# A change to a kernel

A Trainium2 kernel in raw Bass. Each change is traced through the code before it is run; then its result is given, and at the end why.

## The inputs

From the reference program:

~~~python
kernel_name = 'mk_recurrent_d1_jaxref_r4_871e61'
~~~

The reference program's inputs, by name, type and shape:

~~~text
L0_attn_x: float32 [4, 2048, 256]
L0_attn_Wq: float32 [256, 256]
L0_attn_bq: float32 [256]
L0_attn_lnq_g: float32 [256]
L0_attn_lnq_b: float32 [256]
L0_attn_Wk: float32 [256, 256]
L0_attn_bk: float32 [256]
L0_attn_lnk_g: float32 [256]
L0_attn_lnk_b: float32 [256]
L0_attn_Wv: float32 [256, 256]
L0_attn_bv: float32 [256]
L0_attn_lnv_g: float32 [256]
L0_attn_lnv_b: float32 [256]
L0_attn_Wphi_q: float32 [256, 256]
L0_attn_bphi_q: float32 [256]
L0_attn_Wphi_k: float32 [256, 256]
L0_attn_bphi_k: float32 [256]
L0_attn_lna_g: float32 [256]
L0_attn_lna_b: float32 [256]
L0_attn_W1: float32 [256, 1024]
L0_attn_b1: float32 [1024]
L0_attn_W2: float32 [1024, 256]
L0_attn_b2: float32 [256]
L0_attn_gamma: float32 []
L0_attn_conv_w: float32 [256, 16, 5]
L0_attn_conv_b: float32 [256]
L0_ffn_ln1_weight: float32 [256]
L0_ffn_ln1_bias: float32 [256]
L0_ffn_ln2_weight: float32 [256]
L0_ffn_ln2_bias: float32 [256]
L0_ffn_qkv_weight: float32 [384, 256]
L0_ffn_proj_weight: float32 [256, 256]
L0_ffn_router_weight: float32 [16, 256]
L0_ffn_moe_w1: float32 [16, 512, 256]
L0_ffn_moe_w2: float32 [16, 256, 512]
~~~

## The kernel

This version passes the check below. Parts that the changes do not touch are left out, as marked.

~~~python
from contextlib import ExitStack
import concourse.bass as bass
from concourse import mybir
F32 = mybir.dt.float32
F32R = mybir.dt.float32r
BF16 = mybir.dt.bfloat16
I32 = mybir.dt.int32
U32 = mybir.dt.uint32
ALU = mybir.AluOpType
ACT = mybir.ActivationFunctionType
AX_X = mybir.AxisListType.X
P = 128
S, NB, E = 4, 2048, 256
HALVES = E // P
T = S * NB
TILES = T // P
BT = NB // P
H, D = 16, 16
KVH, REP = 4, 4
QKV = E + 2 * KVH * D
# ... lines 21 to 27 left out
GROUP = 4
# ... lines 29 to 75 left out
        mm = pe.matmul(dst, lo, mhi, start=False, stop=end)
    return mm
def build(nc, a, out):
    nc.disable_value_cache = True
    ctx = ExitStack()
    with ctx:
# ... lines 82 to 85 left out
        bank = [ctx.enter_context(nc.psum_tensor(f"bank{i}", [P, 512], F32)) for i in range(8)]
# ... lines 87 to 93 left out
        ident = sb("ident", [P, P])
        one_rows = sb("one_rows", [P, P], F32R)
        ROW_Q, ROW_V, ROW_PHIK, ROW_CONV, ROW_OUT, ROW_QKV, ROWS = 0, 512, 768, 1024, 1280, 1536, 1536 + QKV
        brow2 = sb("brow2", [P, ROWS], F32R)
# ... lines 98 to 108 left out
        wconv = sb("wconv", [P, HALVES, 5, P])
# ... lines 110 to 122 left out
        earlier = sb("earlier", [TILES, TILES], BF16, into=front_only)
# ... lines 124 to 132 left out
        with ExitStack() as own:
# ... lines 134 to 151 left out
            with nc.Block() as block:
                @block.gpsimd
                def _(pool):
                    pool.memset(wconv[:], 0.0).then_inc(conv_blank, 1)
                    pool.memset(brow2[:].bitcast(F32), 0.0).then_inc(rows_blank, 1)
# ... lines 157 to 160 left out
                    for t in (ident, diag, headmask, headmask_t, tri, earlier, ones_f, ones_b):
                        step(pool.memset(t[:], 1.0))
                    step(pool.memset(neg_half[:], -0.5))
                    step(pool.affine_select(out=ident[:], in_=ident[:], compare_op=ALU.is_equal, fill=0.0,
# ... lines 165 to 184 left out
                    step(pool.tensor_scalar(wconv[:], wconv[:], gamma[:, 0:1], None, ALU.mult))
                    for j in range(HALVES):
                        step(pool.tensor_tensor(wconv[:, j, 2], wconv[:, j, 2], ident[:], ALU.add))
# ... lines 188 to 194 left out
                def _(sp):
# ... lines 196 to 213 left out
                    for g in range(H):
                        c = D * (g % 8)
                        sp.dma_start(wconv[c:c + D, g // 8, :, c:c + D], a["conv_t"][g]).then_inc(conv_in, 16)
# ... lines 217 to 220 left out
                    sp.dma_start(brow2[0:1, :].bitcast(F32), brow_hi[:].bitcast(F32)).then_inc(row_two, 16)
                    sp.dma_start(brow2[1:2, :].bitcast(F32), brow_lo[:].bitcast(F32)).then_inc(row_two, 16)
# ... lines 223 to 225 left out
                def _(act):
# ... lines 227 to 238 left out
                    step(act.activation(w2_s[0][:], w2[:], ACT.Copy))
                    act.activation(wa_s[0][:], wa[:], ACT.Copy).then_inc(wa_high, 1)
                    act.wait_ge(sums_made, 1)
                    for j in range(HALVES):
                        step(act.activation(w1[:, j], w1[:, j], ACT.Copy, scale=lna[:, 0, j:j + 1]))
                    step(act.activation(w1_s[0][:], w1[:], ACT.Copy))
# ... lines 245 to 263 left out
                def _(dve):
# ... lines 265 to 271 left out
                    step(dve.tensor_copy(one_rows[:], ones_f[:]))
# ... lines 273 to 278 left out
                    step(dve.tensor_scalar(brow[:, ROW_CONV:ROW_CONV + E], extra[:, E:2 * E], gamma[0:1, 0:1], None, ALU.mult))
# ... lines 280 to 292 left out
        with ExitStack() as own:
# ... lines 294 to 342 left out
            with nc.Block() as block:
# ... lines 344 to 403 left out
                def _(act):
                    def turn(t0):
                        t = t0.back(2)
                        if exists(t, BT):
# ... lines 408 to 410 left out
                            for j in range(HALVES):
                                act.activation(attt[:, j], bank[2 + j][:], ACT.Copy).then_inc(attt_made, 1)
                        t = t0.back(3)
                        if exists(t, BT):
# ... lines 415 to 417 left out
                            for j in range(HALVES):
                                act.activation(ln2t[:, j], bank[2 + j][:], ACT.Copy).then_inc(ln2t_made, 1)
                        t = t0
                        if exists(t, BT):
# ... lines 422 to 424 left out
                            for s in range(S):
                                act.activation(xn[t.odd][:, s], x[t.odd][:, s], ACT.Identity,
                                               bias=norm[t.odd][:, 1, s:s + 1], scale=norm[t.odd][:, 0, s:s + 1]).then_inc(xn_made, 1)
# ... lines 428 to 431 left out
                            for s in range(S):
                                act.activation(xn1[:, s], xn[t.odd][:, s], ACT.Copy,
                                               scale=norm[t.odd][:, 2, s:s + 1]).then_inc(xn1_made, 1)
                        t = t0
                        if exists(t, BT):
# ... lines 437 to 439 left out
                            for j in range(HALVES):
                                act.activation(xnt[:, j], bank[j][:], ACT.Copy).then_inc(xnt_made, 1)
# ... lines 442 to 450 left out
                        if exists(t, BT):
# ... lines 452 to 454 left out
                            for k in range(2):
                                act.activation(after[t.odd][:, 2 * k:2 * k + 2].rearrange("p s e -> p (s e)"), bank[6 + k][:],
                                               ACT.Copy).then_inc(after_made, 1)
# ... lines 458 to 461 left out
                            for s in range(S):
                                act.activation(ln2[t.odd][:, s], sums_of(s), ACT.Identity,
                                               bias=norm2[t.odd][:, 1, s:s + 1], scale=norm2[t.odd][:, 0, s:s + 1]).then_inc(ln2_made, 1)
                        t = t0
                        if exists(t, BT):
                            if later(t, 2):
                                act.wait_ge(mha_step, t.n * MHA - MHA)
                            for s in range(S):
                                act.wait_ge(qkv_done, t.n * S + s + 1)
                                act.activation(qkv[t.odd][:, s], bank[4 + s % 2][:, 0:QKV], ACT.Copy).then_inc(qkv_made, 1)
                    turns(act, BT, 3, turn, 5)
                @block.tensor
                def _(pe):
                    def turned(src, banks, done):
                        for j in range(HALVES):
                            for s in range(S):
                                last = pe.transpose(banks[j][:, s * P:(s + 1) * P], src[:, s, j * P:(j + 1) * P], ident[:])
                        last.then_inc(done, 1)
                    def turn(t0):
                        t = t0.back(2)
                        if exists(t, BT):
# ... lines 483 to 488 left out
                            for k in range(2):
                                pe.matmul(bank[6 + k][:], ident[:], xn[t.odd][:, 2 * k:2 * k + 2].rearrange("p s e -> p (s e)"),
# ... lines 491 to 525 left out
                        if exists(t, BT):
                            pe.wait_ge(xnt_made, t.n * 2 + 2)
                            for s in range(S):
# ... lines 529 to 532 left out
                                pe.matmul(bank[4 + s % 2][:, 0:QKV], one_rows[:], brow2[:, ROW_QKV:], start=True, stop=False)
# ... lines 534 to 539 left out
                def _(dve):
                    dve.memset(score[:], -1e30).then_inc(masked_out, 1)
                    dve.wait_ge(masked_out, 1)
                    def moments(src, tmp, dst, done_stats, done, t):
                        if later(t, 1):
                            dve.wait_ge(done, t.n * S)
                        for s in range(S):
                            dve.bn_stats(tmp[:, s], src[s]).then_inc(done_stats, 1)
# ... lines 548 to 639 left out
        with ExitStack() as own:
# ... lines 641 to 643 left out
            before = sb("before", [TILES, TILES, NX], BF16, own)
# ... lines 645 to 651 left out
            with nc.Block() as block:
# ... lines 653 to 667 left out
                def _(dve):
# ... lines 669 to 678 left out
                    for k in range(2):
                        for half in range(2):
                            part = slice(half * 32, half * 32 + 32)
                            mul = dve.tensor_tensor(place[:, part], bank[1 + half][:].rearrange("p (t e) -> p t e", e=NX),
                                                    hot[k][:, part], ALU.mult)
# ... lines 684 to 703 left out
        tq_plus, nd_done, attn_step, attn_turned, attnt_made = (
            sem("tq_plus"), sem("nd_done"), sem("attn_step"), sem("attn_turned"), sem("attnt_made"))
        conv_done, c_stats, c_mv, c_norm, an_made, res_step = (
            sem("conv_done"), sem("c_stats"), sem("c_mv"), sem("c_norm"), sem("an_made"), sem("res_step"))
        an_turned, ant_made, up_done, gel_made, down_done, s_made = (
            sem("an_turned"), sem("ant_made"), sem("up_done"), sem("gel_made"), sem("down_done"), sem("s_made"))
        s_out = [sem("s_out0"), sem("s_out1")]
        lt_in, scattered, where_made = [sem("lt_in0"), sem("lt_in1")], [sem("scattered0"), sem("scattered1")], sem("where_made")
        ant_high, gel_split = sem("ant_high"), sem("gel_split")
# ... lines 713 to 716 left out
        PAIR = 2
        PAIRS_A = BT // PAIR
        SCATTERS, RING = TILES // 2, 3
# ... lines 720 to 726 left out
        def attend(first, scatters):
            JOBS = SCATTERS if scatters else 2 * BT
            with ExitStack() as mem:
# ... lines 730 to 738 left out
                gel_s = [mine(f"gel_{w}", [P, MLP // P, PAIR * P], F32R) for w in ("hi", "lo")]
# ... lines 740 to 746 left out
                attnt = knt
# ... lines 748 to 764 left out
                an = [tk[:, 6 + p] for p in range(2)]
                gained = tk[:, 8]
                cstats = mine("cstats", [P, 6])
                cmv = [mine(f"cmv{p}", [P, 2]) for p in range(2)]
                cnorm = [mine(f"cnorm{p}", [P, 4]) for p in range(2)]
                ant_s = [[mine(f"ant_{w}{p}", [P, HALVES, PAIR * P], F32R) for w in ("hi", "lo")] for p in range(2)]
                sout = [mine(f"sout{p}", [P, E]) for p in range(2)]
                where = mine("where", [P, JOBS, 2], I32)
                if scatters:
                    lt = [mine(f"lt{p}", [P, E]) for p in range(2)]
                else:
                    picked = [mine(f"job_picked{p}", [P, 2, E]) for p in range(RING)]
                    job_after, job_s, job_x = ([mine(f"job_{w}{p}", [P, E]) for p in range(RING)] for w in ("after", "s", "x"))
                ring = 2 if scatters else RING
                def jobs_early(i):
                    if not scatters:
# ... lines 781 to 790 stand in the diff
                    return h * (JOBS * each) + (j + 1) * each
                def count_of(h, j, each):
                    of_ring = (JOBS - j % ring + ring - 1) // ring
                    return h * (of_ring * each) + (j // ring + 1) * each
                def ring_before(h, j, each):
                    if j >= ring:
                        return count_of(h, j - ring, each)
                    p = j % ring
                    of_ring = (JOBS - p + ring - 1) // ring
                    return h * (of_ring * each)
                def made_before(h, j):
                    if j >= ring:
                        return count(h, j - ring, 1)
                    p = j % ring
                    return h * JOBS - (JOBS - 1 - range(p, JOBS, ring)[-1])
                def tile_of(h, j):
                    if scatters:
                        return bass.ds(h * JOBS + j, 1)
# ... lines 809 to 811 left out
                with nc.Block() as block:
                    @block.sync
                    def _(sp):
# ... lines 815 to 817 left out
                        if not scatters:
                            for q in job_out:
                                sp.sem_inc(q, 16)
                        with sp.Fori(0, 2) as h:
                            b = h + first
                            def next_x():
                                hold(sp, alpha_turned, b + 1, sp_passed)
                                for g in range(2):
                                    sp.dma_start(xa[g], x_groups[:, bass.ds(h * (-GROUPS) + ((first + 1) * GROUPS + g), 1)]
                                                 .rearrange("p a i e -> p (a i) e")).then_inc(ax_in[g], 16)
# ... lines 828 to 830 left out
                            def load(j):
                                p = j % 2
                                if scatters:
# ... lines 834 to 837 left out
                                p = j % RING
                                hold(sp, job_made, made_before(h, j) + JOBS_AHEAD, sp_passed)
                                hold(sp, job_out[p], ring_before(h, j, 16) + 16, sp_passed)
                                for dst, src in ((job_after, after_d), (job_x, a["x"])):
                                    sp.dma_start(dst[p][:], tiles(src, h, j)).then_inc(job_in[p], 16)
                                if j < BT:
                                    sp.dma_start(job_s[p][:], tiles(s_d, h, j)).then_inc(job_s_in[p], 16)
                            def store(j):
                                hold(sp, job_made, count(h, j, 1) + JOBS_AHEAD, sp_passed)
                                sp.dma_start(tiles(out, h, j), job_x[j % RING][:]).then_inc(job_out[j % RING], 16)
                            def store_s(i):
                                hold(sp, s_made, b * BT + i + 1, sp_passed)
                                sp.dma_start(s_d.rearrange("(t p) e -> p t e", p=P)[:, bass.ds(b * BT + i, 1)]
                                             .rearrange("p a e -> p (a e)"), sout[i % 2][:]).then_inc(s_out[i % 2], 16)
                            load(0)
                            load(1)
# ... lines 854 to 868 stand in the diff
                                    store(j)
                                    if j + RING < JOBS:
                                        load(j + RING)
                                    if j == 3:
                                        load_x(3)
                                    if j == BT - 1:
                                        next_x()
                            for q in scattered if scatters else ():
                                hold(sp, q, count_of(h, JOBS - 1, 32), sp_passed)
                            for q in s_out if scatters else ():
                                hold(sp, q, b * (BT // 2 * 16) + (BT // 2 * 16 + 16), sp_passed)
                        if not scatters:
                            for p, q in enumerate(job_out):
                                sp.wait_ge(q, 32 * ((JOBS - p + RING - 1) // RING) + 16)
                        for g in range(2):
                            sp.wait_ge(ax_in[g], (first // 2 + 1) * 80)
                        for q in s_out if scatters else ():
                            sp.wait_ge(q, 16 * (first + 2) * BT // 2 + 16)
                    @block.gpsimd
                    def _(pool):
# ... lines 889 to 895 left out
                        with pool.Fori(0, 2) as h:
# ... lines 897 to 901 left out
                            def job(j):
                                p = j % ring
                                if scatters:
                                    hold(pool, lt_in[p], count_of(h, j, 16), pool_passed)
                                else:
                                    hold(pool, job_made, made_before(h, j) + JOBS_AHEAD, pool_passed)
                                for k in range(2):
                                    rows = bass.IndirectOffsetOnAxis(where[:, j, k:k + 1], axis=0)
                                    if scatters:
                                        pool.indirect_dma_start(buf_d, rows, lt[p][:], None, bounds_check=SLOTS - 1,
                                                                oob_is_err=False).then_inc(scattered[p], 16)
                                    else:
                                        pool.indirect_dma_start(picked[p][:, k], None, h2_d, rows).then_inc(picked_in[p], 16)
                            if scatters:
                                pool.tensor_copy(where[:], to_row[:, bass.ds(h * JOBS, JOBS)]).then_inc(where_made, 1)
                            else:
                                pool.tensor_copy(where[:, 0:BT], from_row[:, bass.ds(h * BT, BT)])
                                pool.tensor_copy(where[:, BT:JOBS], from_row[:, bass.ds(h * BT + 2 * BT, BT)]).then_inc(where_made, 1)
                            hold(pool, where_made, b + 1, pool_passed)
                            norm_x(0)
                            for i in range(BT + 2):
                                if 1 <= i <= BT:
                                    k = i - 1
                                    hold(pool, aq_mv, b * (3 * BT) + 3 * k + 3, pool_passed)
                                    inverse_root([qnorm[k % 2][:, r] for r in range(4)], [qmv[k % 2][:, :, r] for r in range(2)],
                                                 Chain(pool, aq_norm, b * (4 * BT) + 4 * k, pool_passed))
                                if i % GROUP == 0 and i // GROUP + 1 < GROUPS:
# ... lines 929 to 934 stand in the diff
                                             Chain(pool, c_norm, b * (4 * BT) + 4 * i, pool_passed))
                                if scatters:
                                    for j in jobs_late(i):
                                        job(j)
                                elif i >= 2:
                                    job(own(i - 2))
                                step = Chain(pool, res_step, b * (2 * BT) + 2 * i)
                                pool.wait_ge(an_made, b * BT + i + 1)
                                step(pool.tensor_tensor(gained, an[i % 2], ga_row[:], ALU.mult))
                                step(pool.tensor_tensor(xnb[:, i], xnb[:, i], gained, ALU.add))
                            if scatters:
                                for q in scattered:
                                    hold(pool, q, count_of(h, JOBS - 1, 32), pool_passed)
                            else:
                                job(own(BT - 2))
                                job(own(BT - 1))
                                for p, q in enumerate(picked_in):
                                    hold(pool, q, count_of(h, range(p, JOBS, RING)[-1], 32), pool_passed)
                            pool.wait_ge(s_made, b * BT + BT)
                    @block.scalar
                    def _(act):
                        with act.Fori(0, 2) as h:
                            b = h + first
                            def silu(jobs):
                                for j in () if scatters else jobs:
                                    act.wait_ge(job_mixed, count(h, j, 1))
                                    act.activation(picked[j % RING][:, 1], picked[j % RING][:, 0], ACT.Tanh, scale=0.5).then_inc(job_silu, 1)
                            def norm_x(i):
# ... lines 963 to 965 left out
                                act.activation(xnb[:, i], xa[g % 2][:, k], ACT.Identity,
                                               bias=xnorm[g % 2][:, 1, k:k + 1], scale=xnorm[g % 2][:, 0, k:k + 1]).then_inc(axn_made, 1)
                            for i in range(GROUP):
                                norm_x(i)
                            for i in range(BT + 4):
                                if i < BT:
# ... lines 972 to 974 left out
                                    act.activation(xtile[i % 2][0].rearrange("p j c -> p (j c)"), bank[0][:, 0:E], ACT.Copy).then_inc(xt_high, 1)
# ... lines 976 to 979 left out
                                if 0 <= k < BT:
# ... lines 981 to 986 left out
                                    for r in range(3):
# ... lines 988 to 992 left out
                                        act.activation(dst, src, ACT.Identity, bias=n[:, 1, r:r + 1],
                                                       scale=n[:, 0, r:r + 1]).then_inc(qkvn_made, 1)
                                k = i - 3
                                if 0 <= k < BT:
                                    act.wait_ge(qkt_done, b * BT + k + 1)
                                    act.wait_ge(kt_made, b * BT + k + 1)
                                    for j in range(HALVES):
                                        act.activation(tq[:, j, k * P:(k + 1) * P],
                                                       bank[6][:, j * P:(j + 1) * P], ACT.Identity,
# ... lines 1002 to 1006 left out
                            def phi_q(g):
                                act.wait_ge(phiq_done, b * (2 * GROUPS) + 2 * g + 2)
                                for j in range(HALVES):
                                    act.activation(tq[:, j, g * GROUP * P:(g + 1) * GROUP * P], bank[PHI_BANKS[g][j]][:], ACT.Tanh,
                                                   bias=phiq_bias[:, j:j + 1]).then_inc(tq_made, 1)
                            phi_q(0)
                            act.wait_ge(max_step, b * MAXS + MAXS)
                            for c in range(4):
                                act.activation(alpha_t[:, c * 512:(c + 1) * 512], bank[2 + c][0:H, :], ACT.Exp, bias=small[:, 8:9],
                                               accum_out=small[:, 10 + c:11 + c]).then_inc(alpha_exp, 1)
                            act.activation(small[:, 14:15], small[:, 9:10], ACT.Exp).then_inc(alpha_exp, 1)
                            phi_q(1)
                            act.wait_ge(alpha_turned, b + 1)
                            act.activation(alpha[:].rearrange("p i h -> p (i h)"), bank[2][:, 0:BT * H], ACT.Copy).then_inc(alpha_made, 1)
                            phi_q(2)
                            phi_q(3)
                            def norm_attention(k):
                                act.wait_ge(c_norm, b * (4 * BT) + 4 * k + 4)
# ... lines 1025 to 1037 stand in the diff
                                    if k == 0:
# ... lines 1039 to 1045 stand in the diff
                                    if r == 0 and g >= 2:
# ... lines 1047 to 1065 stand in the diff
                    @block.tensor
                    def _(pe):
                        with pe.Fori(0, 2) as h:
                            b = h + first
                            for i in range(BT + 4):
                                if i < BT:
                                    pe.wait_ge(axn_made, b * BT + i + 1)
                                    if i >= 1:
                                        pe.wait_ge(xt_made, b * BT + i)
                                    for j in range(HALVES):
                                        mm = pe.transpose(bank[0][:, j * P:(j + 1) * P], xnb[:, i, j * P:(j + 1) * P], ident[:])
                                    mm.then_inc(xt_done, 1)
                                k = i - 1
                                if 0 <= k < BT:
                                    pe.wait_ge(xt_made, b * BT + k + 1)
                                    if k >= 2:
                                        pe.wait_ge(qkvn_made, b * (3 * BT) + 3 * (k - 1))
                                    qk_bank, v_bank = bank[2 + 2 * (k % 2)], bank[3 + 2 * (k % 2)]
                                    for dst, c, width in ((qk_bank[:], ROW_Q, 2 * E), (v_bank[:, 0:E], ROW_V, E)):
                                        pe.matmul(dst, one_rows[:], brow2[:, c:c + width], start=True, stop=False)
# ... lines 1086 to 1089 left out
                                if 0 <= k < BT:
# ... lines 1091 to 1094 left out
                                    for c in range(4):
                                        mm = pe.transpose(bank[6][:, c * P:(c + 1) * P], qkn[k % 2][:, c * P:(c + 1) * P], ident[:])
                                    mm.then_inc(qkt_done, 1)
                                k = i - 4
                                if 0 <= k < BT:
# ... lines 1100 to 1102 left out
                                    pe.matmul(bank[1][:, 0:E], one_rows[:], brow2[:, ROW_PHIK:ROW_PHIK + E], start=True, stop=False)
# ... lines 1104 to 1125 left out
                                    mm = pe.matmul(bank[2 + c][0:H, :], qheads_k[:, j], knt[:, j, c * 512:(c + 1) * 512], start=j == 0, stop=j == 1)
                            mm.then_inc(score_done, 1)
                            phi_q(1)
                            pe.wait_ge(max_step, b * MAXS + 1)
                            phi_q(2)
                            hold(pe, alpha_exp, b * 5 + 5, pe_passed)
                            for i in range(BT):
                                mm = pe.transpose(bank[2][:, i * H:(i + 1) * H], alpha_t[:, i * P:(i + 1) * P], ident[0:H, 0:H])
                            mm.then_inc(alpha_turned, 1)
                            pe.wait_ge(norm_step, b * NORMS + NORMS)
                            for j in range(HALVES):
                                pe.matmul(bank[3][:, 2 * j:2 * j + 2], headmask_t[:, j * P:(j + 1) * P], small[:, 14:16], start=True, stop=True)
                            pe.wait_ge(tq_made, b * (2 * GROUPS) + 4)
                            for i in range(BT):
                                pe.wait_ge(pks_made, b * BT + i + 1)
                                for j in range(HALVES):
# ... lines 1142 to 1148 stand in the diff
                                    if i % GROUP == 0:
                                        pe.wait_ge(tq_plus, b * GROUPS + i // GROUP + 1)
                                    if i >= 1:
                                        pe.wait_ge(attn_step, b * (3 * BT) + 3 * i)
                                    for j in range(HALVES):
                                        mm = pe.matmul(bank[2][:, j * (P + 8):(j + 1) * (P + 8)], tq[:, j, i * P:(i + 1) * P], kvblk[:, j], start=True, stop=True)
                                    mm.then_inc(nd_done, 1)
                                k = i - 1
                                if 0 <= k < BT:
                                    pe.wait_ge(attn_step, b * (3 * BT) + 3 * k + 3)
                                    if k == 0:
                                        pe.wait_ge(tq_made, b * (2 * GROUPS) + 2 * GROUPS)
                                    if k >= 1:
                                        pe.wait_ge(attnt_made, b * BT + k)
# ... lines 1163 to 1181 stand in the diff
                                        pe.wait_ge(ant_made, b * BT + k)
# ... lines 1183 to 1189 stand in the diff
                                    for f in range(F_CHUNKS):
                                        if f % 2 == 0 and g * F_CHUNKS + f >= 4:
                                            pe.wait_ge(gel_made, b * (PAIRS_A * F_CHUNKS) + g * F_CHUNKS + f - 2)
                                        mm = split_product(pe, bank[f // 2 % 2][:, f % 2 * PAIR * P:(f % 2 + 1) * PAIR * P],
# ... lines 1194 to 1200 stand in the diff
                                    for r in range(PAIR):
                                        n = g * PAIR + r
                                        if n >= 2:
                                            pe.wait_ge(s_made, b * BT + n - 1)
                                        dst = bank[7 if n % 2 == 0 else 3][:, 0:E]
                                        pe.matmul(dst, one_rows[:], brow2[:, ROW_OUT:ROW_OUT + E], start=True, stop=False)
                                        mm = split_product(pe, dst, [[w[:, f, r * P:(r + 1) * P] for w in gel_s] for f in range(F_CHUNKS)],
                                                           [[w[:, f] for w in w2_s] for f in range(F_CHUNKS)], start=False)
                                        mm.then_inc(down_done, 1)
                            pe.wait_ge(s_made, b * BT + BT)
                    @block.vector
                    def _(dve):
                        if not scatters:
                            dve.sem_inc(job_made, JOBS_AHEAD)
                        else:
                            for q in s_out:
                                dve.sem_inc(q, 16)
                        with dve.Fori(0, 2) as h:
# ... lines 1219 to 1245 left out
                            def jobs(joined, mixed):
                                if not scatters:
# ... lines 1248 to 1251 left out
                            def stats_x(g, half):
# ... lines 1253 to 1256 left out
                                for k in tiles:
                                    dve.bn_stats(xstats[:, k], xa[g % 2][:, k]).then_inc(ax_stats, 1)
# ... lines 1259 to 1263 left out
                            for i in range(BT + 4):
# ... lines 1265 to 1270 left out
                                if 0 <= k < BT:
# ... lines 1272 to 1274 left out
                                    for r in range(3):
                                        src = bank[2 + 2 * (k % 2)][:, r * E:(r + 1) * E] if r < 2 else bank[3 + 2 * (k % 2)][:, 0:E]
                                        dve.bn_stats(qstats[:, r], src).then_inc(aq_stats, 1)
# ... lines 1278 to 1318 left out
                            def plus_one(g):
                                dve.wait_ge(tq_made, b * (2 * GROUPS) + 2 * g + 2)
                                part = tq[:, :, g * GROUP * P:(g + 1) * GROUP * P]
                                dve.tensor_scalar(part, part, 1.0, None, ALU.add).then_inc(tq_plus, 1)
# ... lines 1323 to 1332 left out
                            dve.memset(attnt[:, :, 0:2], 0.0)
                            dve.memset(attnt[:, :, NB + 2:NB + 4], 0.0).then_inc(ends_zero, 1)
                            step = Chain(dve, kv_step, b * KVS)
                            dve.wait_ge(kv_done, b * BT + BT)
                            step(dve.tensor_copy(spread[:].rearrange("p j c -> p (j c)"), bank[3][:, 0:4]))
                            halves = [(j, bank[6 + j], slice(j * P, (j + 1) * P)) for j in range(HALVES)]
                            step.also(dve.tensor_tensor(ksum[:, :, 0], phik_zero[:], spread[:, :, 0], ALU.mult))
                            step.also(dve.tensor_tensor(kvt[:, 0], bank[6][:, 0:P], gv_row[:, 0:P], ALU.mult))
                            step(dve.tensor_tensor(kvt[:, 1], bank[7][:, 0:P], gv_row[:, P:E], ALU.mult))
                            for j, raw, half in halves:
                                step.also(dve.scalar_tensor_tensor(kvt[:, j], bv_row[:, half], raw[:, P:P + 1], kvt[:, j], ALU.mult, ALU.add))
                            step.also(dve.tensor_tensor(ksum[:, 0, 1:2], bank[6][:, P:P + 1], ksum[:, 0, 0:1], ALU.add))
                            step(dve.tensor_tensor(ksum[:, 1, 1:2], bank[7][:, P:P + 1], ksum[:, 1, 0:1], ALU.add))
                            for j, raw, half in halves:
                                step.also(dve.scalar_tensor_tensor(kvblk[:, j, 0:P], kvt[:, j], spread[:, j, 1:2], diag[:], ALU.mult, ALU.mult))
                            step.also(dve.tensor_scalar(ksum[:, 0, 1:2], ksum[:, 0, 1:2], spread[:, 0, 1:2], None, ALU.mult))
                            step(dve.tensor_scalar(ksum[:, 1, 1:2], ksum[:, 1, 1:2], spread[:, 1, 1:2], None, ALU.mult))
# ... lines 1350 to 1356 stand in the diff
                                    step = Chain(dve, attn_step, b * (3 * BT) + 3 * i)
                                    dve.wait_ge(nd_done, b * BT + i + 1)
                                    both = bank[2][:, 0:2 * (P + 8)].rearrange("p (j c) -> p j c", j=HALVES)
                                    step(dve.tensor_scalar(den[:], both[:, :, P:P + 8], EPS_DEN, None, ALU.add))
                                    step(dve.reciprocal(den[:], den[:]))
                                    if i >= 2:
                                        dve.wait_ge(attn_turned, b * BT + i - 1)
# ... lines 1364 to 1385 stand in the diff
                                        dve.wait_ge(down_done, b * BT + g * PAIR)
                                    for f in range(F_CHUNKS):
                                        at = b * (2 * PAIRS_A * F_CHUNKS) + 2 * (g * F_CHUNKS + f)
                                        hi, lo = gel_s
                                        dve.wait_ge(gel_made, b * (PAIRS_A * F_CHUNKS) + g * F_CHUNKS + f + 1)
                                        dve.tensor_copy(hi[:, f], gel[:, f % 4]).then_inc(gel_split, 1)
# ... lines 1392 to 1398 stand in the diff
                                        dve.wait_ge(res_step, b * (2 * BT) + 2 * n + 2)
                                        if scatters:
                                            dve.wait_ge(s_out[n % 2], b * (BT // 2 * 16) + (n // 2 * 16 + 16))
                                        elif n >= 2:
                                            dve.wait_ge(join_step, count(h, own(n - 2), 2))
                                        dve.tensor_tensor(sout[n % 2][:], bank[7 if n % 2 == 0 else 3][:, 0:E], xnb[:, n], ALU.add).then_inc(s_made, 1)
                                        jobs([own(n)], ())
        attend(0, scatters=True)
        with ExitStack() as own:
            CHUNK = 2 * P
            CHUNKS = CAP // CHUNK
            UNROLL = 2 * CHUNKS
            FC = FFN // P
            rows_in = [sb(f"rows_in{p}", [P, 2, E], F32, own) for p in range(2)]
            rows_t = sb("rows_t", [P, HALVES, CHUNK], F32, own)
            up_w = [sb(f"up_w{p}", [P, HALVES, FFN], F32, own) for p in range(2)]
# ... lines 1415 to 1430 left out
            with nc.Block() as block:
# ... lines 1432 to 1463 left out
                def _(pe):
# ... lines 1465 to 1467 left out
                    with pe.Fori(0, NX // 2) as b:
                        def turn_rows(i):
# ... lines 1470 to 1472 left out
                            for j in range(HALVES):
                                for r in range(2):
                                    mm = pe.transpose(bank[2 + p][:, j * CHUNK + r * P:j * CHUNK + r * P + P],
                                                      rows_in[p][:, r, j * P:(j + 1) * P], ident[:])
# ... lines 1477 to 1520 left out
                def _(dve):
# ... lines 1522 to 1524 left out
                    with dve.Fori(0, NX // 2) as b:
# ... lines 1526 to 1543 left out
                        for i, odd, c, p in steps(b):
# ... lines 1545 to 1547 left out
                            for half in range(2):
                                part = slice(2 * half, 2 * half + 2)
# ... lines 1550 to 1552 left out
                                dve.tensor_tensor(lo[:, part], hid[p][:, part], hi[:, part], ALU.subtract).then_inc(hid_split, 1)
# ... lines 1554 to 1556 left out
        attend(2, scatters=False)
# ... lines 1558 to 1581 left out
~~~

## The check

Each version is built for the chip and then run in the instruction-level simulator with its race detector on. The run must end, and the outputs must be finite and agree with the reference within bounds. A version can fail by a data race, a semaphore race, a deadlock, NaN or inf, wrong values, a read of memory that it has not written, or a refusal by the build. The simulator fills memory that was never written with NaN and refuses most reads of bytes that still belong to an earlier tile. The race detector takes semaphore waits and drains, with what follows from them, as order. Queue order serves between TensorE's matmuls and transposes, except in the row-tile case below; on another engine it does not order a compute instruction's write after an earlier compute instruction's read, whatever the distance. It also counts as data races, when nothing orders them, two engines on one PSUM bank and 32-partition quadrant, reads included; two matmuls from different row tiles of one tiling mode into one bank and quadrant; and two Pool instructions in which different Q7 cores both read or both write the same 16 partitions, the cores being counted from each operand's start partition. A wait on an engine's compute instruction covers its earlier compute instructions. Most reads of SBUF or PSUM bytes last written under another tensor's name are refused, padding included.

## Change 1, to the kernel above

~~~diff
--- before.py
+++ after.py
@@ -781,10 +781,8 @@
                         return [i] if 0 <= i < BT else []
                     return [i // 2] if i % 2 and 0 <= i < BT else []
                 def jobs_late(i):
-                    if not 0 <= i < BT:
-                        return []
-                    each = (JOBS - 8) / BT
-                    return list(range(8 + int(each * i), 8 + int(each * (i + 1))))
+                    return [JOBS - BT + i] if 4 <= i < BT else []
+                jobs_amid = list(range(BT // 2, JOBS - BT + 4)) if scatters else []
                 def own(n):
                     return BT + n
                 def count(h, j, each):
@@ -854,15 +852,14 @@
                             load_x(2)
                             if scatters:
                                 load_x(3)
-                                for j in range(2, 8):
+                                for j in (*range(2, BT // 2), *jobs_amid):
                                     load(j)
-                                for i in range(BT + 5):
+                                next_x()
+                                for i in range(BT + 6):
                                     for j in jobs_late(i):
                                         load(j)
-                                    if i == 0:
-                                        next_x()
-                                    if i >= 5:
-                                        store_s(i - 5)
+                                    if i >= 6:
+                                        store_s(i - 6)
                             else:
                                 load(2)
                                 for j in range(JOBS):
@@ -929,6 +926,8 @@
                                     norm_x(i // GROUP + 1)
                                 for j in jobs_early(i):
                                     job(j)
+                            for j in jobs_amid:
+                                job(j)
                             for i in range(BT):
                                 hold(pool, c_mv, b * BT + i + 1, pool_passed)
                                 inverse_root([cnorm[i % 2][:, r:r + 1] for r in range(4)], [cmv[i % 2][:, r:r + 1] for r in range(2)],
@@ -1025,13 +1024,13 @@
                                 if k >= 2:
                                     act.wait_ge(an_turned, b * BT + k - 1)
                                     act.wait_ge(res_step, b * (2 * BT) + 2 * (k - 1))
-                                act.activation(an[k % 2], bank[6][:, 0:E], ACT.Identity, bias=cnorm[k % 2][:, 1:2],
+                                act.activation(an[k % 2], bank[6][:, k % 2 * E:(k % 2 + 1) * E], ACT.Identity, bias=cnorm[k % 2][:, 1:2],
                                                scale=cnorm[k % 2][:, 0:1]).then_inc(an_made, 1)
                             def amid_hidden(i):
-                                return 0 < i - 6 and i % PAIR == 1 and i - 4 < BT
-                            for i in range(BT + 7):
-                                if 0 <= i - 5 < BT and not amid_hidden(i - 1):
-                                    norm_attention(i - 5)
+                                return 0 < i - 5 and i % PAIR == 0 and i - 3 < BT
+                            for i in range(BT + 6):
+                                if 0 <= i - 4 < BT and not amid_hidden(i - 1):
+                                    norm_attention(i - 4)
                                 k = i - 1
                                 if 0 <= k < BT:
                                     act.wait_ge(attn_turned, b * BT + k + 1)
@@ -1039,7 +1038,7 @@
                                         act.wait_ge(score_done, b * 2 + 2)
                                     act.activation(attnt[:, :, 2 + k * P:2 + (k + 1) * P],
                                                    bank[4][:, 0:E].rearrange("p (j c) -> p j c", j=HALVES), ACT.Copy).then_inc(attnt_made, 1)
-                                k = i - 5
+                                k = i - 4
                                 if 0 <= k < BT:
                                     g, r = k // PAIR, k % PAIR
                                     act.wait_ge(an_turned, b * BT + k + 1)
@@ -1047,19 +1046,19 @@
                                         act.wait_ge(up_done, b * (PAIRS_A * F_CHUNKS) + (g - 1) * F_CHUNKS)
                                     act.activation(ant_s[g % 2][0][:, :, r * P:(r + 1) * P],
                                                    bank[5][:, 0:E].rearrange("p (j c) -> p j c", j=HALVES), ACT.Copy).then_inc(ant_high, 1)
-                                k = i - 6
+                                k = i - 5
                                 if 0 <= k < BT and k % PAIR == PAIR - 1:
                                     g = k // PAIR
                                     for f in range(F_CHUNKS):
                                         at = b * (PAIRS_A * F_CHUNKS) + g * F_CHUNKS + f
                                         if f == F_CHUNKS // 2 and amid_hidden(i):
-                                            norm_attention(i - 4)
+                                            norm_attention(i - 3)
                                         if f % 2 == 0:
                                             act.wait_ge(up_done, at + 2)
                                         if g * F_CHUNKS + f >= 4:
                                             act.wait_ge(gel_split, b * (2 * PAIRS_A * F_CHUNKS) + 2 * (g * F_CHUNKS + f - 3))
                                         act.activation(gel[:, f % 4], bank[f // 2 % 2][:, f % 2 * PAIR * P:(f % 2 + 1) * PAIR * P], ACT.Gelu, bias=b1c[:, f:f + 1]).then_inc(gel_made, 1)
-                                k = i - 7
+                                k = i - 6
                                 if 0 <= k < BT and k % PAIR == PAIR - 1:
                                     silu([own(k - 1), own(k)])
                             act.wait_ge(s_made, b * BT + BT)
@@ -1142,7 +1141,7 @@
                                     mm = pe.matmul(bank[6 + j][:, 0:P + 1], pks[i % 2][:, j * P:(j + 1) * P], vn[:, i, j], start=i == 0, stop=i == BT - 1)
                                 mm.then_inc(kv_done, 1)
                             phi_q(3)
-                            for i in range(BT + 7):
+                            for i in range(BT + 6):
                                 if i < BT:
                                     if i == 0:
                                         pe.wait_ge(kv_step, b * KVS + KVS)
@@ -1163,19 +1162,20 @@
                                     for j in range(HALVES):
                                         mm = pe.transpose(bank[4][:, j * P:(j + 1) * P], attn[k % 2][:, j * P:(j + 1) * P], ident[:])
                                     mm.then_inc(attn_turned, 1)
-                                k = i - 4
+                                k = i - 3
                                 if 0 <= k < BT:
                                     pe.wait_ge(attnt_made, b * BT + min(k + 2, BT))
                                     pe.wait_ge(ends_zero, b + 1)
-                                    if k >= 1:
-                                        pe.wait_ge(an_made, b * BT + k)
-                                    pe.matmul(bank[6][:, 0:E], one_rows[:], brow2[:, ROW_CONV:ROW_CONV + E], start=True, stop=False)
+                                    if k >= 2:
+                                        pe.wait_ge(an_made, b * BT + k - 1)
+                                    conv = bank[6][:, k % 2 * E:(k % 2 + 1) * E]
+                                    pe.matmul(conv, one_rows[:], brow2[:, ROW_CONV:ROW_CONV + E], start=True, stop=False)
                                     for j in range(HALVES):
                                         for tap in range(5):
-                                            mm = pe.matmul(bank[6][:, j * P:(j + 1) * P], attnt[:, j, k * P + tap:k * P + tap + P], wconv[:, j, tap],
+                                            mm = pe.matmul(conv[:, j * P:(j + 1) * P], attnt[:, j, k * P + tap:k * P + tap + P], wconv[:, j, tap],
                                                            start=False, stop=j == 1 and tap == 4)
                                     mm.then_inc(conv_done, 1)
-                                k = i - 5
+                                k = i - 4
                                 if 0 <= k < BT:
                                     pe.wait_ge(an_made, b * BT + k + 1)
                                     if k >= 1:
@@ -1183,7 +1183,7 @@
                                     for j in range(HALVES):
                                         mm = pe.transpose(bank[5][:, j * P:(j + 1) * P], an[k % 2][:, j * P:(j + 1) * P], ident[:])
                                     mm.then_inc(an_turned, 1)
-                                k = i - 6
+                                k = i - 5
                                 if 0 <= k < BT and k % PAIR == PAIR - 1:
                                     g = k // PAIR
                                     pe.wait_ge(ant_made, b * BT + k + 1)
@@ -1194,7 +1194,7 @@
                                                            [[w[:, j, f * P:(f + 1) * P] for w in w1_s] for j in range(HALVES)],
                                                            [[w[:, j] for w in ant_s[g % 2]] for j in range(HALVES)])
                                         mm.then_inc(up_done, 1)
-                                k = i - 7
+                                k = i - 6
                                 if 0 <= k < BT and k % PAIR == PAIR - 1:
                                     g = k // PAIR
                                     pe.wait_ge(gel_split, b * (2 * PAIRS_A * F_CHUNKS) + 2 * (g + 1) * F_CHUNKS)
@@ -1350,7 +1350,7 @@
                             step.also(dve.tensor_scalar(kvblk[:, 0, P:P + 8], diag[:, 0:P:D], ksum[:, 0, 1:2], None, ALU.mult))
                             step(dve.tensor_scalar(kvblk[:, 1, P:P + 8], diag[:, 0:P:D], ksum[:, 1, 1:2], None, ALU.mult))
                             assert step.done == KVS
-                            for i in range(BT + 7):
+                            for i in range(BT + 6):
                                 if i == 2:
                                     plus_one(3)
                                 if i < BT:
@@ -1364,22 +1364,22 @@
                                     step(dve.tensor_tensor(attn[i % 2].rearrange("p (j h d) -> p j h d", j=HALVES, d=D),
                                                            both[:, :, 0:P].rearrange("p j (h d) -> p j h d", d=D),
                                                            den[:].unsqueeze(3).to_broadcast((P, HALVES, 8, D)), ALU.mult))
-                                k = i - 4
+                                k = i - 3
                                 if 0 <= k < BT:
                                     dve.wait_ge(conv_done, b * BT + k + 1)
                                     if k >= 1:
                                         dve.wait_ge(c_mv, b * BT + k)
-                                    dve.bn_stats(cstats[:], bank[6][:, 0:E]).then_inc(c_stats, 1)
+                                    dve.bn_stats(cstats[:], bank[6][:, k % 2 * E:(k % 2 + 1) * E]).then_inc(c_stats, 1)
                                     hold(dve, c_stats, b * BT + k + 1, dve_passed)
                                     dve.bn_aggr(cmv[k % 2][:], cstats[:]).then_inc(c_mv, 1)
-                                k = i - 5
+                                k = i - 4
                                 if 0 <= k < BT:
                                     g, r = k // PAIR, k % PAIR
                                     dve.wait_ge(ant_high, b * BT + k + 1)
                                     part = slice(r * P, (r + 1) * P)
                                     dve.tensor_tensor(ant_s[g % 2][1][:, :, part], bank[5][:, 0:E].rearrange("p (j c) -> p j c", j=HALVES),
                                                       ant_s[g % 2][0][:, :, part], ALU.subtract).then_inc(ant_made, 1)
-                                k = i - 6
+                                k = i - 5
                                 if 0 <= k < BT and k % PAIR == PAIR - 1:
                                     g = k // PAIR
                                     if g >= 1:
@@ -1392,7 +1392,7 @@
                                         dve.wait_ge(gel_split, at + 1)
                                         dve.tensor_tensor(lo[:, f], gel[:, f % 4], hi[:, f], ALU.subtract).then_inc(gel_split, 1)
                                     jobs((), [own(k - 1), own(k)])
-                                k = i - 7
+                                k = i - 6
                                 if 0 <= k < BT and k % PAIR == PAIR - 1:
                                     for n in range(k - PAIR + 1, k + 1):
                                         dve.wait_ge(down_done, b * BT + n + 1)
~~~

### Trace

1. The diff, hunk by hunk.
- `jobs_late` gives one job per trip for 4 <= i < BT; the new `jobs_amid` is a list.
- SP loads `jobs_amid` early, moves `next_x()` ahead of the late loop, and shifts `store_s` from i-5 to i-6 with BT+6 trips.
- Pool runs `jobs_amid` before its attention loop.
- ACT: `norm_attention` reads half `k % 2` of bank 6. The stages move from i-5/6/7 to i-4/5/6, and `amid_hidden` moves with them.
- PE: conv moves to i-3, targets `conv = bank[6][:, k % 2 * E:...]`, and its wait becomes `if k >= 2: an_made >= b*BT + k - 1`. The later stages each move by one.
- DVE: `bn_stats` reads the matching half at i-3, and the later stages each move by one.

2. Job coverage. BT = 2048/128 = 16, TILES = 64, and JOBS with scatters = 32. Early jobs are i//2 for odd i below 16, so 0..7. `jobs_amid` is range(8, 20). Late jobs are 16+i for i = 4..15, so 20..31. Each job appears once, in ascending order, both on SP (0, 1, then 2..7, 8..19, 20..31) and on Pool. With `scatters` false `jobs_amid` is empty, and the scatter branches are not entered.

3. Can SP and Pool block each other over the two `lt` slots? The body of the scatter load is left out; if load j needs the scatter of job j-2, loads 8..19 are released by Pool's amid jobs, which the printed lines make wait only on `lt_in`. `next_x` then waits for `alpha_turned`, which comes from PE's transposes of alpha and asks nothing of late loads. No cycle is visible there.

4. Can the shift of `store_s` form a loop? `s_made` for tile n waits on `s_out[n % 2]`, hence on store n-2. SP issues that store in trip n+4, after load 16+(n+4), which would need job n+18, scattered in Pool's trip n+2. That trip needs `c_mv` n+3 before its job. DVE makes c_mv for k = n+2 in trip n+5, while `s_made` for n comes in trip n+6 (n odd) or n+7 (n even). The count is available beforehand, so the chain ends. The last store is i-6 = 15 at i = 21, the last of 22 trips.

5. Hidden normalisation. At ACT trip i = 6, `amid_hidden(6)` is true (1 > 0, even, 3 < 16), so `norm_attention(3)` sits inside the Gelu loop for k = 1. It needs c_norm of tile 3, from conv(3) in PE trip 6. PE issues conv before the up projection of that same trip, and conv(3) needs an_made of 2 and attnt_made of 5. attnt tile 4 is made in ACT trip 5, earlier. Trip 7 skips norm 3 because `amid_hidden(6)` holds. At i = 18, norm 15 is hidden (15 < 16); the last trip, 21, has k = 15 for down. Each norm runs exactly once, and no cycle shows.

6. Bank 6, first use. Before the loop bank 6 holds the kv product. DVE reads it in the steps counted by `kv_step`, and PE waits `kv_step >= b*KVS + KVS` at i = 0. conv(0), in trip 3, is thus ordered after those reads.

7. Bank 6, second use: what orders conv(1) after the reads of conv(0)? conv(0) fills columns 0:256 and increments `conv_done`. DVE in trip 3 runs `dve.bn_stats(cstats[:], bank[6][:, 0:256])`. ACT later runs `norm_attention(0)`, reading the same columns. In PE trip 4, conv(1) writes columns 256:512 of the same bank. A bank is 2 KiB, 512 fp32, so both halves are one bank, and both engines use all 128 partitions. The new guard `if k >= 2` gives conv(1) no `an_made` wait at all.

8. Other waits could still cover the read.
- PE trip 4 waits `attn_step >= 3*4 = 12`. That is DVE's third step of attn tile 3, in DVE trip 3, and it stands before `bn_stats` of k = 0 in the same trip. It covers only DVE's earlier instructions.
- `nd_done` and the transpose into bank 4 add nothing beyond attn_step and attnt_made.
- `attnt_made >= 3` covers attnt tile 2, in ACT trip 3; `norm_attention(0)` is in ACT trip 4.
- `ends_zero` is an earlier DVE memset.
- PE trip 3 has k = -1 for the transpose of `an`, so it does not wait there.
So neither `bn_stats(0)` nor `norm_attention(0)` is ordered before conv(1). In the other direction they wait only for conv_done of 1 and for c_norm, so they are not held until conv(1) finishes either.

9. A middle trip, k = 5, PE trip 8. Its guard is `an_made >= 4`, covering norms 0..3. Trip 7 asks `an_made >= 4` for its transpose of tile 3. attnt_made of 7 is from ACT trip 7. norm(4) runs at the top of ACT trip 8, and attn_step of 24 precedes `bn_stats(4)` in DVE trip 7. The overlap recurs with the reads of tile 4, so this is not a first-trip accident.

10. Does using different columns make that legal? The Trainium skill's PSUM page says collisions go by bank and 32-partition quadrant, and disjoint columns of one bank still collide between a TensorE write and a VectorE or ScalarE read. The split in halves removes the byte overlap only. The start flag on conv(1) clears the bank's bits but not conv(0)'s finished data, so the values themselves would survive.

11. Remaining places: `an` has two slots, and `norm_attention(k)` for k >= 2 still waits `an_turned` k-1 and `res_step` 2(k-1). `cmv` alternates by k % 2 as before. bank 5 is covered by PE's `ant_made` wait.

12. Weighing: job coverage, store order and stage shifts close on the printed lines. The relaxed conv guard lets PE write bank 6 while VectorE and ScalarE read its other half, already at conv(1) of the first half-loop and with no covering wait. The expected result is a data race in the form of a PSUM bank conflict, met before any other fault.

Verdict before the run: it fails with a data race (chance of passing: 4 in 100).

### Result

The version failed with a data race.

~~~text
PsumBankConflict: PSUM bank conflict (core 0): DVE READ(bank6) and the earlier PE WRITE(bank6) both use PSUM bank 6, partitions 0-31, and nothing orders them: the earlier instruction is PE instruction #1390 and engine DVE is only synchronized with PE instructions through #1379.
Prior Instruction I-9464 :  PE Matmult out=[dt.float32@bank6_set+384:[[512, 128], [1, 128]]] in=[dt.float32@wconv_set+640:[[1280, 128], [1, 128]], dt.float32@knt_0_set+2180:[[4104, 128], [1, 128]]] start_tensor_calc=False stop_tensor_calc=False tile_size=(128, 128) tile_position=(0, 0) 
Current Instruction I-12516 : DVE BNStats wait:S[conv_done]>=R[DVE_tmp_12513] out=[dt.float32@cstats_0_set:[[6, 128], [1, 6]]] in=[dt.float32@bank6_set:[[512, 128], [1, 256]]]  update:S[c_stats]++1
~~~

## Trying a fix

Steps 7 and 8 found it. PE #1390 writes `bank6`+384 from `knt_0`+2180 = 2052 + 128, so conv(1), half j = 1; DVE's `bn_stats(0)` reads columns 0 to 255, synchronized only through #1379, conv(0)'s last matmul. This repair orders conv(k) after both readers of conv(k-1).

~~~diff
--- before.py
+++ after.py
@@ -1167,6 +1167,6 @@
                                     pe.wait_ge(attnt_made, b * BT + min(k + 2, BT))
                                     pe.wait_ge(ends_zero, b + 1)
-                                    if k >= 2:
-                                        pe.wait_ge(an_made, b * BT + k - 1)
+                                    if k >= 1:
+                                        pe.wait_ge(an_made, b * BT + k)
                                     conv = bank[6][:, k % 2 * E:(k % 2 + 1) * E]
                                     pe.matmul(conv, one_rows[:], brow2[:, ROW_CONV:ROW_CONV + E], start=True, stop=False)
~~~

`an_made` of k covers norm(k-1) and, through `c_norm` and `c_mv`, `bn_stats(k-1)`, so no reader meets conv(k) in bank 6. The risk is a cycle with the earlier stages: at even i, conv(i-3) needs norm(i-4) from the top of the same ACT trip, and the hidden norm(i-3) needs only that conv; the next conv follows the up products. Job order and halves stay. A fault hidden behind this one, perhaps in left-out lines, remains possible. Chance of passing: 86 in 100.

The patched version passed the check.

The run confirms that the restored `an_made` guard orders both readers of bank 6 before the next conv, with no deadlock; the patched version was not run on a chip. The patch cures the fault and gives up the overlap of conv(k) with the reads of tile k-1, so the column halves gain none. The stage shifts and job order stay. In the forecast, "needs only that conv" is false: hidden norm(i-3) also waits for `c_norm`, `an_turned` and `res_step`.

## Why change 1 failed

The check's rule decides it: two engines in one PSUM bank and quadrant need an order, reads included. Before the change, `if k >= 1: pe.wait_ge(an_made, b * BT + k)` held each conv until the previous tile's `norm_attention`. A run on a chip is harmed when the accesses overlap: the Trainium skill's PSUM page says such pairs, disjoint columns included, raise PSUM_COLLISION and corrupt reads.

The trace in hindsight. The forecast of a data race was right. Steps 7 and 8 decided it. The ACT read of tile 0 against conv(1), and the recurrence at k = 5 in step 9, were not reported by a run, but the lines support both.

Step 3: "loads 8..19 are released by Pool's amid jobs" is false under its own assumption. Loads 8 and 9 would need jobs 6 and 7, which are early jobs; amid jobs 8..17 release loads 10..19. That step also rested on the left-out scatter load. The patched version's pass settles the doubts of steps 3 to 5 on deadlock, for the simulator, since it keeps those lines except the conv guard that step 5 uses, and there it asks for one more `an_made`.

To carry over. When a change splits a PSUM bank into column halves to loosen a wait between two engines, recount the waits by bank and quadrant: disjoint columns do not separate the accesses of two engines, reads included.
